# Layer-0 edge scores on the vector engine: the per-pair head reductions regrouped into half-group reductions, and the step order adjusted

A Trainium2 kernel in raw Bass, reviewed for correctness before it was run.

## The reference

~~~python
import numpy as np
import jax
import jax.numpy as jnp
def _softmax(x, axis=-1):
    return jax.nn.softmax(x, axis=axis)
def _gelu(x):
    return jax.nn.gelu(x, approximate=True)
def _silu(x):
    return jax.nn.silu(x)
def _sigmoid(x):
    return jax.nn.sigmoid(x)
def _layernorm(x, axis=-1, eps=1e-05):
    m = jnp.mean(x, axis=axis, keepdims=True)
    v = jnp.var(x, axis=axis, keepdims=True)
    return (x - m) / jnp.sqrt(v + eps)
def _scatter_add(tgt, idx, src, axis=0):
    return tgt.at[idx].add(src)
def _segment_sum(src, seg, n):
    return jax.ops.segment_sum(src, seg, n)
kernel_name = 'mk_gnn_resnorm_d4_gnn_r32_dba441'
def setup_inputs(seed: int=0):
    np.random.seed(seed)
    _w = jnp.asarray
    def _rec_inputs():
        import jax
        import jax.numpy as jnp
        _gk = jax.random.key(seed)
        x = -0.0003713 + 1 * jax.random.normal(jax.random.fold_in(_gk, 1), (3125, 256), jnp.float32)
        _s = jax.random.randint(jax.random.fold_in(_gk, 2), (25000,), 0, 3125, jnp.int32)
        _d = jax.random.randint(jax.random.fold_in(_gk, 3), (25000,), 0, 3125, jnp.int32)
        _loop = jnp.arange(3125, dtype=jnp.int32)
        src = jnp.concatenate([_s, _d, _loop])
        dst = jnp.concatenate([_d, _s, _loop])
        _o = jnp.argsort(dst, stable=True)
        src = src[_o]
        dst = dst[_o]
        edge_attr_3 = -1.09012e-05 + 0.99985 * jax.random.normal(jax.random.fold_in(_gk, 12), (53125, 3), jnp.float32)
        return (x, src, dst, edge_attr_3)
    x, src, dst, edge_attr_3 = _rec_inputs()
    def _L0_gnn_setup():
        import jax, jax.numpy as jnp
        import numpy as np
        N = 50000
        E = 12500
        IN = 256
        H = 8
        D = 32
        EF = 3
        key = jax.random.key(seed)
        ks = jax.random.split(key, 8)
        x = jax.random.normal(ks[0], (N, IN), dtype=jnp.float32)
        edge_index = jax.random.randint(ks[1], (2, E), 0, N, dtype=jnp.int64)
        edge_attr = jax.random.normal(ks[2], (E, EF), dtype=jnp.float32)
        W = jax.random.normal(ks[3], (H * D, IN), dtype=jnp.float32) * np.float32(np.sqrt(2.0 / (IN + H * D)))
        a_src = jax.random.normal(ks[4], (H, D), dtype=jnp.float32) * np.float32(np.sqrt(2.0 / (H + D)))
        a_dst = jax.random.normal(ks[5], (H, D), dtype=jnp.float32) * np.float32(np.sqrt(2.0 / (H + D)))
        edge_W = jax.random.normal(ks[6], (H * D, EF), dtype=jnp.float32) * np.float32(np.sqrt(2.0 / (EF + H * D)))
        edge_b = jnp.zeros((H * D,), dtype=jnp.float32)
        bias = jnp.zeros((H * D,), dtype=jnp.float32)
        return {'x': x, 'W': W, 'a_src': a_src, 'a_dst': a_dst, 'edge_W': edge_W, 'edge_b': edge_b, 'bias': bias, 'edge_attr': edge_attr, 'edge_index': edge_index}
    _L0_gnn_all = _L0_gnn_setup()
    _L0_gnn_in = {k: v for k, v in _L0_gnn_all.items() if k in ('W', 'a_src', 'a_dst', 'edge_W', 'edge_b', 'bias')}
    del _L0_gnn_all
    def _L1_gnn_setup():
        import jax, jax.numpy as jnp
        import numpy as np
        N_NODES = 50000
        N_EDGES = 25000
        D_IN = 256
        D_HID = 256
        D_OUT = 256
        def _sage_conv(x, src, dst, Wl, bl, Wr, num_nodes):
            msg = x[src]
            agg = jax.ops.segment_sum(msg, dst, num_segments=num_nodes)
            deg = jax.ops.segment_sum(jnp.ones((src.shape[0],), x.dtype), dst, num_segments=num_nodes)
            mean = agg / jnp.maximum(deg, 1.0)[:, None]
            return jnp.einsum('nd,od->no', mean, Wl) + bl + jnp.einsum('nd,od->no', x, Wr)
        key = jax.random.key(seed)
        ks = jax.random.split(key, 12)
        x = jax.random.normal(ks[0], (N_NODES, D_IN), dtype=jnp.float32)
        edge_index = jax.random.randint(ks[1], (2, N_EDGES), 0, N_NODES, dtype=jnp.int32)
        def lin(k, dout, din):
            return jax.random.normal(k, (dout, din), dtype=jnp.float32) * (1.0 / np.sqrt(din))
        return {'x': x, 'edge_index': edge_index, 'W1l': lin(ks[2], D_HID, D_IN), 'b1l': jnp.zeros((D_HID,), jnp.float32), 'W1r': lin(ks[3], D_HID, D_IN), 'W2l': lin(ks[4], D_HID, D_HID), 'b2l': jnp.zeros((D_HID,), jnp.float32), 'W2r': lin(ks[5], D_HID, D_HID), 'W3l': lin(ks[6], D_OUT, D_HID), 'b3l': jnp.zeros((D_OUT,), jnp.float32), 'W3r': lin(ks[7], D_OUT, D_HID)}
    _L1_gnn_all = _L1_gnn_setup()
    _L1_gnn_in = {k: v for k, v in _L1_gnn_all.items() if k in ('W1l', 'b1l', 'W1r', 'W2l', 'b2l', 'W2r', 'W3l', 'b3l', 'W3r')}
    del _L1_gnn_all
    def _L2_gnn_setup():
        import jax, jax.numpy as jnp
        import numpy as np
        N_NODES = 50000
        N_EDGES = 25000
        D_IN = 256
        D_OUT = 256
        key = jax.random.key(seed)
        k1, k2, k3, k4 = jax.random.split(key, 4)
        x = jax.random.normal(k1, (N_NODES, D_IN), dtype=jnp.float32)
        edge_index = jax.random.randint(k2, (2, N_EDGES), 0, N_NODES, dtype=jnp.int64)
        glorot = (6.0 / (D_IN + D_OUT)) ** 0.5
        W = jax.random.uniform(k3, (D_OUT, D_IN), minval=-glorot, maxval=glorot, dtype=jnp.float32)
        b = jnp.zeros((D_OUT,), dtype=jnp.float32)
        return {'x': x, 'edge_index': edge_index, 'W': W, 'b': b}
    _L2_gnn_all = _L2_gnn_setup()
    _L2_gnn_in = {k: v for k, v in _L2_gnn_all.items() if k in ('W', 'b')}
    del _L2_gnn_all
    def _L3_gnn_setup():
        import jax, jax.numpy as jnp
        import numpy as np
        N_NODES = 10000
        N_EDGES = 10000
        FEA = 256
        HID = 256
        HEADS = 4
        ODIM = HID // HEADS
        NEG_SLOPE = 0.2
        def _gat_layer(x, W, al, ar, b, src, dst):
            n = x.shape[0]
            z = (x @ W).reshape(n, HEADS, ODIM)
            el = jnp.sum(z * al, axis=-1)
            er = jnp.sum(z * ar, axis=-1)
            e = jax.nn.leaky_relu(el[src] + er[dst], negative_slope=NEG_SLOPE)
            e_max = jax.ops.segment_max(e, dst, num_segments=n)
            ex = jnp.exp(e - e_max[dst])
            denom = jax.ops.segment_sum(ex, dst, num_segments=n)
            alpha = ex / denom[dst]
            msg = z[src] * alpha[:, :, None]
            out = jax.ops.segment_sum(msg, dst, num_segments=n)
            out = out + x.reshape(n, HEADS, ODIM)
            out = out + b.reshape(HEADS, ODIM)
            out = jax.nn.elu(out)
            return out.reshape(n, HID)
        key = jax.random.key(seed)
        ks = jax.random.split(key, 12)
        inp = {'features': jax.random.normal(ks[0], (N_NODES, FEA), dtype=jnp.float32), 'src': jax.random.randint(ks[1], (N_EDGES,), 0, N_NODES, dtype=jnp.int32), 'dst': jax.random.randint(ks[2], (N_EDGES,), 0, N_NODES, dtype=jnp.int32), 'W0': jax.random.normal(ks[3], (FEA, HID), dtype=jnp.float32) * (1.0 / np.sqrt(FEA)), 'al0': jax.random.normal(ks[4], (HEADS, ODIM), dtype=jnp.float32) * 0.1, 'ar0': jax.random.normal(ks[5], (HEADS, ODIM), dtype=jnp.float32) * 0.1, 'b0': jnp.zeros((HID,), dtype=jnp.float32), 'W1': jax.random.normal(ks[6], (HID, HID), dtype=jnp.float32) * (1.0 / np.sqrt(HID)), 'al1': jax.random.normal(ks[7], (HEADS, ODIM), dtype=jnp.float32) * 0.1, 'ar1': jax.random.normal(ks[8], (HEADS, ODIM), dtype=jnp.float32) * 0.1, 'b1': jnp.zeros((HID,), dtype=jnp.float32)}
        return inp
    _L3_gnn_all = _L3_gnn_setup()
    _L3_gnn_in = {k: v for k, v in _L3_gnn_all.items() if k in ('W0', 'al0', 'ar0', 'b0', 'W1', 'al1', 'ar1', 'b1')}
    del _L3_gnn_all
    return {'x': x, 'src': src, 'dst': dst, 'edge_attr_3': edge_attr_3, 'L0_gnn_W': _L0_gnn_in['W'], 'L0_gnn_a_src': _L0_gnn_in['a_src'], 'L0_gnn_a_dst': _L0_gnn_in['a_dst'], 'L0_gnn_edge_W': _L0_gnn_in['edge_W'], 'L0_gnn_edge_b': _L0_gnn_in['edge_b'], 'L0_gnn_bias': _L0_gnn_in['bias'], 'L1_gnn_W1l': _L1_gnn_in['W1l'], 'L1_gnn_b1l': _L1_gnn_in['b1l'], 'L1_gnn_W1r': _L1_gnn_in['W1r'], 'L1_gnn_W2l': _L1_gnn_in['W2l'], 'L1_gnn_b2l': _L1_gnn_in['b2l'], 'L1_gnn_W2r': _L1_gnn_in['W2r'], 'L1_gnn_W3l': _L1_gnn_in['W3l'], 'L1_gnn_b3l': _L1_gnn_in['b3l'], 'L1_gnn_W3r': _L1_gnn_in['W3r'], 'L2_gnn_W': _L2_gnn_in['W'], 'L2_gnn_b': _L2_gnn_in['b'], 'L3_gnn_W0': _L3_gnn_in['W0'], 'L3_gnn_al0': _L3_gnn_in['al0'], 'L3_gnn_ar0': _L3_gnn_in['ar0'], 'L3_gnn_b0': _L3_gnn_in['b0'], 'L3_gnn_W1': _L3_gnn_in['W1'], 'L3_gnn_al1': _L3_gnn_in['al1'], 'L3_gnn_ar1': _L3_gnn_in['ar1'], 'L3_gnn_b1': _L3_gnn_in['b1']}
def reference(x, src, dst, edge_attr_3, L0_gnn_W, L0_gnn_a_src, L0_gnn_a_dst, L0_gnn_edge_W, L0_gnn_edge_b, L0_gnn_bias, L1_gnn_W1l, L1_gnn_b1l, L1_gnn_W1r, L1_gnn_W2l, L1_gnn_b2l, L1_gnn_W2r, L1_gnn_W3l, L1_gnn_b3l, L1_gnn_W3r, L2_gnn_W, L2_gnn_b, L3_gnn_W0, L3_gnn_al0, L3_gnn_ar0, L3_gnn_b0, L3_gnn_W1, L3_gnn_al1, L3_gnn_ar1, L3_gnn_b1):
    import jax
    import jax.numpy as jnp
    def _L0_gnn_ref(x, W, a_src, a_dst, edge_W, edge_b, bias, edge_attr, edge_index):
        import jax, jax.numpy as jnp
        import numpy as np
        N = 50000
        E = 12500
        IN = 256
        H = 8
        D = 32
        EF = 3
        n = x.shape[0]
        h = (x @ W.T).reshape(n, H, D)
        src, dst = (edge_index[0], edge_index[1])
        h_src = h[src]
        h_dst = h[dst]
        alpha = jnp.einsum('ehd,hd->eh', h_src, a_src) + jnp.einsum('ehd,hd->eh', h_dst, a_dst)
        enc = jax.nn.relu(edge_attr @ edge_W.T + edge_b).reshape(-1, H, D)
        alpha = alpha + jnp.sum(enc * h_dst, axis=-1)
        alpha = jnp.where(alpha >= 0, alpha, 0.2 * alpha)
        amax = jax.ops.segment_max(alpha, dst, num_segments=n)
        ex = jnp.exp(alpha - amax[dst])
        denom = jax.ops.segment_sum(ex, dst, num_segments=n)
        attn = ex / jnp.maximum(denom[dst], 1e-10)
        out = jax.ops.segment_sum(h_src * attn[..., None], dst, num_segments=n)
        return out.reshape(n, H * D) + bias
    def _L1_gnn_ref(x, edge_index, W1l, b1l, W1r, W2l, b2l, W2r, W3l, b3l, W3r):
        import jax, jax.numpy as jnp
        import numpy as np
        N_NODES = 50000
        N_EDGES = 25000
        D_IN = 256
        D_HID = 256
        D_OUT = 256
        def _sage_conv(x, src, dst, Wl, bl, Wr, num_nodes):
            msg = x[src]
            agg = jax.ops.segment_sum(msg, dst, num_segments=num_nodes)
            deg = jax.ops.segment_sum(jnp.ones((src.shape[0],), x.dtype), dst, num_segments=num_nodes)
            mean = agg / jnp.maximum(deg, 1.0)[:, None]
            return jnp.einsum('nd,od->no', mean, Wl) + bl + jnp.einsum('nd,od->no', x, Wr)
        src, dst = (edge_index[0], edge_index[1])
        n = x.shape[0]
        h = _sage_conv(x, src, dst, W1l, b1l, W1r, n)
        h = jax.nn.relu(h)
        h = _sage_conv(h, src, dst, W2l, b2l, W2r, n)
        h = jax.nn.relu(h)
        h = _sage_conv(h, src, dst, W3l, b3l, W3r, n)
        return h
    def _L2_gnn_ref(x, edge_index, W, b):
        import jax, jax.numpy as jnp
        import numpy as np
        N_NODES = 50000
        N_EDGES = 25000
        D_IN = 256
        D_OUT = 256
        N = x.shape[0]
        loop = jnp.arange(N, dtype=edge_index.dtype)
        src = jnp.concatenate([edge_index[0], loop])
        dst = jnp.concatenate([edge_index[1], loop])
        deg = jax.ops.segment_sum(jnp.ones_like(src, dtype=x.dtype), dst, num_segments=N)
        deg_inv_sqrt = jnp.where(deg > 0, jax.lax.rsqrt(jnp.maximum(deg, 1.0)), 0.0)
        norm = deg_inv_sqrt[src] * deg_inv_sqrt[dst]
        h = jnp.einsum('nd,od->no', x, W)
        msg = h[src] * norm[:, None]
        out = jax.ops.segment_sum(msg, dst, num_segments=N) + b
        return jax.nn.relu(out)
    def _L3_gnn_ref(features, src, dst, W0, al0, ar0, b0, W1, al1, ar1, b1):
        import jax, jax.numpy as jnp
        import numpy as np
        N_NODES = 10000
        N_EDGES = 10000
        FEA = 256
        HID = 256
        HEADS = 4
        ODIM = HID // HEADS
        NEG_SLOPE = 0.2
        def _gat_layer(x, W, al, ar, b, src, dst):
            n = x.shape[0]
            z = (x @ W).reshape(n, HEADS, ODIM)
            el = jnp.sum(z * al, axis=-1)
            er = jnp.sum(z * ar, axis=-1)
            e = jax.nn.leaky_relu(el[src] + er[dst], negative_slope=NEG_SLOPE)
            e_max = jax.ops.segment_max(e, dst, num_segments=n)
            ex = jnp.exp(e - e_max[dst])
            denom = jax.ops.segment_sum(ex, dst, num_segments=n)
            alpha = ex / denom[dst]
            msg = z[src] * alpha[:, :, None]
            out = jax.ops.segment_sum(msg, dst, num_segments=n)
            out = out + x.reshape(n, HEADS, ODIM)
            out = out + b.reshape(HEADS, ODIM)
            out = jax.nn.elu(out)
            return out.reshape(n, HID)
        x = _gat_layer(features, W0, al0, ar0, b0, src, dst)
        x = _gat_layer(x, W1, al1, ar1, b1, src, dst)
        return x
    edge_index = jnp.stack([src, dst])
    x = _layernorm(x + _L0_gnn_ref(x, L0_gnn_W, L0_gnn_a_src, L0_gnn_a_dst, L0_gnn_edge_W, L0_gnn_edge_b, L0_gnn_bias, edge_attr_3, edge_index), axis=-1)
    x = _layernorm(x + _L1_gnn_ref(x, edge_index, L1_gnn_W1l, L1_gnn_b1l, L1_gnn_W1r, L1_gnn_W2l, L1_gnn_b2l, L1_gnn_W2r, L1_gnn_W3l, L1_gnn_b3l, L1_gnn_W3r), axis=-1)
    x = _layernorm(x + _L2_gnn_ref(x, edge_index, L2_gnn_W, L2_gnn_b), axis=-1)
    x = _layernorm(x + _L3_gnn_ref(x, src, dst, L3_gnn_W0, L3_gnn_al0, L3_gnn_ar0, L3_gnn_b0, L3_gnn_W1, L3_gnn_al1, L3_gnn_ar1, L3_gnn_b1), axis=-1)
    return x
_drawn_inputs = setup_inputs
def setup_inputs(seed=0):
    import zlib
    import numpy as np
    out = dict(_drawn_inputs(seed))
    spreads = {'L0_gnn_edge_b': (0.0, 0.1),
     'L0_gnn_bias': (0.0, 0.1),
     'L1_gnn_b1l': (0.0, 0.1),
     'L1_gnn_b2l': (0.0, 0.1),
     'L1_gnn_b3l': (0.0, 0.1),
     'L2_gnn_b': (0.0, 0.1),
     'L3_gnn_b0': (0.0, 0.1),
     'L3_gnn_b1': (0.0, 0.1)}
    factors = {'L3_gnn_ar0': 10.519, 'L3_gnn_ar1': 13.178}
    for name, (base, spread) in spreads.items():
        noise = np.random.default_rng([zlib.crc32(name.encode()), seed]).standard_normal(out[name].shape)
        drawn = base * np.exp(spread * noise) if base else spread * noise
        out[name] = jnp.asarray(drawn.astype(out[name].dtype))
    for name, factor in factors.items():
        out[name] = (out[name] * factor).astype(out[name].dtype)
    return out
~~~

## The kernel before

This version passed the check below.

Parts that the change does not touch are left out, as marked.

~~~python
import concourse.bass as bass
from concourse import mybir
from contextlib import ExitStack
F32 = mybir.dt.float32
I32 = mybir.dt.int32
BF16 = mybir.dt.bfloat16
F16 = mybir.dt.float16
ALU = mybir.AluOpType
ACT = mybir.ActivationFunctionType
AX = mybir.AxisListType
N, E, D = 3125, 53125, 256
P = 128
FC = D // P
TILES = -(-E // P)
TILES += -TILES % 32
PAD_E = TILES * P
NPAD = -(-N // (5 * P)) * 5 * P
CW = 4 * P
CHUNKS = [(0, P)] + [(lo, CW) for lo in range(P, NPAD, CW)]
NCH = len(CHUNKS)
ROW_OF = [lo // P for lo, _ in CHUNKS]
ROWS = NPAD // P
WIDE = NPAD + P
BIG = 1.0e30
EPS = 1e-5
TW = D + 16
T = 8
NG = TILES // T
SLOTS = T + 1
LINKS = T + 2
LAYERS = [("gat_edge", 8, D + 16), ("sum", 0, D), ("sum", 0, D), ("sum", 0, D), ("sum", 0, D),
          ("gat", 4, D + 8), ("gat", 4, D + 8)]
NL = len(LAYERS)
ATT = [l for l in range(NL) if LAYERS[l][0] != "sum"]
LN_STAGES = [0, 3, 4, 6]
ROOT_STAGES = [0, 1, 2]
MEAN_LAYERS = [1, 2, 3]
FROM_ACT_STAGES = [4, 5, 6]
TO_ACT_STAGES = [5, 6]
DEN_PARTS = (range(0, 5), range(5, ROWS))
INV_BANKS = (2, 3, 4, 5, 6, 7, 2)
INDEX_LOADS = 8
LOADS = 12
LOADED = 16 * LOADS
CONSTS = 4 + 3 * 4
SUMS = [l for l in range(NL) if LAYERS[l][0] == "sum"]
STORES = [[0, 0]]
# ... lines 48 to 51 left out
SEG_LOADS = {0: 64, 5: 48, 6: 48}
SEGS = 4
ATTR = 4 * PAD_E // P
HEAD = D // 8 + 1
TABLES_ASIDE = 16 * 4
ASIDE = 16 * 3 * 4
SUM_BUFS = 4
PENS = 3 * P + 1
TQ = TILES // 4
PARTS = 3
LANDED_BEFORE = {l: 16 * T * NG // SUM_BUFS * ATT.index(l) for l in ATT}
PACK = 4
PACKS = TILES // PACK
SPAN = 36
KEYS = ROWS * SPAN
CP = 14
NCK = -(-PACKS // CP)
CC = 448
LAST_CHUNK = 232
COLUMNS = -(-N // CC) * CC
PIECES = COLUMNS // CC
FULL = CP * (NCK - 1)
PITCH = CC + SPAN
CLEARS = 7
CLEAR = PITCH // 2 // CLEARS + 1
HQ = 5
NQ = ROWS // HQ
PACKS_OF = [min(CP, PACKS - c * CP) for c in range(NCK)]
PIECE = HQ * CC // 2
HALVES = ((0, 13), (13, ROWS))
KEY_BUFS = 8
LO_TILES = 16
ADJ_STORED = 16 * NCK // 2
MORE_STEPS = 11
def is_last(g):
    return isinstance(g, int) and g == NG - 1
def gnn_program(nc, a, out, stop):
    last_stage = NL - 1 if stop is None else stop
    ctx = ExitStack()
    with ctx:
        def sb(name, shape, dt=F32):
            return ctx.enter_context(nc.sbuf_tensor(name, shape, dt))
        def sem(name):
            return ctx.enter_context(nc.semaphore(name))
# ... lines 96 to 166 left out
        enc = low[:, 4768:4768 + 4 * 8 * HEAD].rearrange("p (b t d) -> p b t d", b=2, t=2)
        prod = norm[:, 0:4 * 8 * HEAD].rearrange("p (b t d) -> p b t d", b=2, t=2)
        attr = norm[0:4 * PARTS * PARTS, 1280:1280 + T * P].bitcast(BF16).rearrange("p (b e) -> p b e", b=2)
        early = acc[:, :, :].rearrange("p f n -> p (f n)")
# ... lines 171 to 198 left out
        more_weighed = weighed[:, :, 0:SPAN]
        al = sb("al", [P, 64])
        al3 = sb("al3", [P, 64])
        pens = sb("pens", [64, 2, PENS])
# ... lines 203 to 232 left out
        ps = ctx.enter_context(nc.psum_tensor("ps", [P, 8, 512], F32))
# ... lines 234 to 258 left out
        tables = {l: nc.dram_tensor(f"table{l}", (NPAD, LAYERS[l][2]), F32, kind="Internal").ap() for l in ATT}
        scores = {l: nc.dram_tensor(f"scores{l}", (NPAD, 4 * PARTS), BF16, kind="Internal").ap() for l in (5, 6)}
        in_tiles = nc.dram_tensor("in_tiles", (NG, T * P), BF16, kind="Internal").ap()
        attr_parts = nc.dram_tensor("attr_parts", (4 * PARTS * PARTS, PAD_E), BF16, kind="Internal").ap()
        w_edge_parts = nc.dram_tensor("w_edge_parts", (PARTS, 4, D), BF16, kind="Internal").ap()
        pen_ends = nc.dram_tensor("pen_ends", (2, TILES), F32, kind="Internal").ap()
        adjacency = nc.dram_tensor("adjacency", (P, ROWS, COLUMNS + CC), F16, kind="Internal").ap()
        degree_roots = nc.dram_tensor("degree_roots", (1, NPAD), F32, kind="Internal").ap()
        inverse_degrees = nc.dram_tensor("inverse_degrees", (1, NPAD), F32, kind="Internal").ap()
        pen_rows = nc.dram_tensor("pen_rows", (TILES, PENS), F32, kind="Internal").ap()
# ... lines 269 to 276 left out
        h_ready = sem("h_ready")
        prod_ready = sem("prod_ready")
        reduced = sem("reduced")
        rows_free = sem("rows_free")
        seg_landed = [sem("seg_landed0"), sem("seg_landed1")]
# ... lines 282 to 452 left out
        def src_rows(l, par):
            W = LAYERS[l][2]
# ... lines 455 to 484 left out
        def later(g, ahead):
            return None if isinstance(g, int) and g + ahead >= NG else g + ahead
        def next_group(j, h, ahead):
            return (j + ahead) % SUM_BUFS, h + (j + ahead) // SUM_BUFS
        def pair_of(j, h):
            return j % 2, 2 * h + j // 2
        def edge_pe(pe, l, turns, sum_turns):
            mm = nc.tensor.matmul
            H = 8
            TH = T * H
# ... lines 495 to 497 left out
            def encode(m, j, h, q):
                par, turn = pair_of(j, h)
                if q == 0:
                    pe.wait_ge(attr_landed[par], 16 * (turn + 1))
                if not (q == 0 and isinstance(m, int) and m == 0):
                    pe.wait_ge(enc_copied, 4 * m + q)
                for i in range(2):
# ... lines 505 to 507 left out
            def spread(m, j, h, q):
# ... lines 509 to 511 left out
                pe.wait_ge(span_landed[q], 32 * (m + 1))
                if not (q < 2 and isinstance(m, int) and m == 0):
                    pe.wait_ge(prod_ready, 4 * m + q - 1)
                for i in range(2):
                    k = 2 * q + i
                    ins = mm(h_ps[q % 2][:, i, :], edge_turned[:, par, k, :], spans[:, k, H:TW], start=True, stop=True)
                ins.then_inc(h_ready, 1)
            def turn_scores(n):
                if not (isinstance(n, int) and n == 0):
                    pe.wait_ge(resc_copied, n)
                wait_alone(pe, al_ready, n + 1)
# ... lines 523 to 530 left out
            def sum_tiles(par, b, ks):
# ... lines 532 to 534 left out
                return ins
            def sums(g, b, half, ks):
                if ks[0] == 0:
                    pe.wait_ge(onehot_ready, g + 1)
                pe.wait_ge(msg_ready, 2 * g + half + 1)
                return sum_tiles(b % 2, b, ks)
            def turned(par):
# ... lines 542 to 544 left out
            def turn_sums(g, b):
                par = b % 2
                pe.wait_ge(node_copied, g + 1)
                if not (isinstance(g, int) and g == 0):
                    pe.wait_ge(windows_done, g)
                turned(par).then_inc(sum_ready, 1)
# ... lines 551 to 630 left out
        SUM_ORDER = [(0, q) for q in range(NQ - 1)] + [(1, q) for q in range(NQ - 2)] + [(0, NQ - 1), (1, NQ - 2), (1, NQ - 1)]
        SUM_ORDER += [(c, q) for c in range(2, PIECES) for q in range(NQ)]
        USED_AT = {of: i + 1 for i, of in enumerate(SUM_ORDER)}
# ... lines 634 to 670 left out
        def gat_pe(pe, l, turns, sum_turns):
            mm = nc.tensor.matmul
            H = 4
            TH = T * H
# ... lines 675 to 690 left out
            def rescales(n, par):
                if not (isinstance(n, int) and n == 0):
                    pe.wait_ge(rescaled, ag + n)
                wait_alone(pe, ex_ready, ag + n + 1)
                mm(gat_resc_ps, head_any[:, :], resc_by_f[par][:, :], start=True, stop=True).then_inc(resc_ready, 1)
            def sum_tiles(par, b, ks):
# ... lines 697 to 699 left out
                return ins
            def sums(g, b, half, ks):
                if ks[0] == 0:
                    pe.wait_ge(onehot_ready, ag + g + 1)
                pe.wait_ge(msg_ready, 2 * (ag + g) + half + 1)
                return sum_tiles(b % 2, b, ks)
            def turned(par):
# ... lines 707 to 753 left out
        def node_pe(pe, s):
# ... lines 755 to 768 left out
            def denominators(part):
                H = 9 if s == 0 else LAYERS[s][1]
# ... lines 771 to 773 left out
            def factors(i):
# ... lines 775 to 783 left out
                H = LAYERS[s][1]
# ... lines 785 to 788 left out
            def inverse_rows(i):
                H = LAYERS[s][1]
# ... lines 791 to 853 left out
            if s in ATT:
                for half in range(2):
                    denominators(half)
                for i in range(2):
                    inverse_rows(i)
# ... lines 859 to 890 left out
        def edge_act(act, l):
            H = 8
            TH = T * H
            def hot(g, par, half):
                if half == 0:
                    if isinstance(g, int) and g == 0:
                        act.wait_ge(consts, CONSTS)
                        act.wait_ge(tables_aside, TABLES_ASIDE)
                        act.wait_ge(aside, ASIDE)
                    else:
                        act.wait_ge(windows_done, g - 1)
                for k in range(4 * half, 4 * half + 4):
                    ins = nc.scalar.activation(edge_hot[par][:, k, :], iota[:, 0:P], ACT.Abs, scale=-1.0,
                                               bias=local[:, bass.ds(g * T + k, 1)])
                if half == 1:
                    ins.then_inc(hot_step, 1)
                    act.wait_ge(hot_step, g + 1)
                    nc.scalar.activation(edge_hot[par], edge_hot[par], ACT.Relu, scale=-1.0, bias=unit[:, :]).then_inc(onehot_ready, 1)
            def encoded(m, q):
                at = 4 * m + q
                act.wait_ge(enc_ready, at + 1)
                if not (isinstance(at, int) and at < 2):
                    act.wait_ge(prod_ready, at - 1)
                nc.scalar.activation(enc[:, q % 2, :, :].rearrange("p t (h d) -> p t h d", h=H)[:, :, :, 1:HEAD],
                                     enc_ps.rearrange("p t (h d) -> p t h d", h=H), ACT.Relu).then_inc(enc_copied, 1)
# ... lines 916 to 930 left out
            def rescale_node(g, par):
                node = act.value_load(base[0:1, bass.ds(g, 1)], min_val=0, max_val=N)
                if isinstance(g, int) and g == 0:
                    act.wait_ge(acc_cleared, 1)
                act.wait_ge(resc_copied, g + 1)
# ... lines 936 to 980 left out
        def gat_act(act, l):
            H = 4
            TH = T * H
# ... lines 984 to 1000 left out
            def near_group(n, par):
                if not (isinstance(n, int) and n < 2):
                    act.wait_ge(er_ready, gl + n - 1)
                nc.scalar.activation(near[:, par, :, :], near_all[:, bass.ds(n * T, T), :], ACT.Copy).then_inc(near_copied, 1)
# ... lines 1005 to 1050 left out
        def node_act(act, s):
# ... lines 1052 to 1075 left out
            def middle(i):
                if s not in FROM_ACT_STAGES or i >= NCH:
                    return
                lo, n = CHUNKS[i]
                if s == 4:
                    if i == 0:
                        act.wait_ge(layer_added, len(SUMS))
                    elif i > 1:
                        act.wait_ge(u_turned, lb + i - 1)
                    for f in range(FC):
                        ins = nc.scalar.activation(u[i % 2][:, f, 0:n], acc[:, f, lo:lo + n], ACT.Relu, bias=bias[:, 4, f:f + 1])
                else:
                    act.wait_ge(to_act, NCH * TO_ACT_STAGES.index(s) + i + 1)
                if s in (5, 6):
                    nc.scalar.activation(t[i % 2][:, :, 0:n], chunk_in(s, i)[:, :, 0:n], ACT.Relu, scale=-1.0).then_inc(below_ready, 1)
                    act.wait_ge(below_ready, NCH * (s - 5) + i + 1)
                    ins = nc.scalar.activation(t[i % 2][:, :, 0:n], t[i % 2][:, :, 0:n], ACT.Exp, scale=-1.0)
                ins.then_inc(from_act, 1)
            def roots_out(i):
                lo, n = CHUNKS[i]
                if s in ROOT_STAGES and not last:
                    act.wait_ge(root_ready, NCH * ROOT_STAGES.index(s) + i + 1)
                    for f in range(FC):
                        ins = nc.scalar.activation(acc[:, f, lo:lo + n], ps[:, 4 + f, 0:n], ACT.Identity,
                                                   bias=bias[:, s + 1, f:f + 1])
                    ins.then_inc(root_held, 1)
            def rows_out(i, half):
                banks = row_banks(i, s, last)
                cut = (len(banks) + 1) // 2
                if half == 0:
                    tables_stored(act, cb + i - 2)
                for b, held in banks[:cut] if half == 0 else banks[cut:]:
                    act.wait_ge(row_ready, rb + ROW_OF[i] + held[-1] + 1)
                    to = tb(w, (cb + i) % 2)[:, held[0]:held[-1] + 1, :]
                    of = ps[:, b, 0:len(held) * w].rearrange("p (k w) -> p k w", k=len(held))
                    if s == 3:
                        at = ROW_OF[i] + held[0]
                        ins = nc.scalar.activation(to[:, 0, :], of[:, 0, :], ACT.Copy, scale=root_of_degree[:, at:at + 1])
                    else:
                        ins = nc.scalar.activation(to, of, ACT.Copy)
                    ins.then_inc(row_out, len(held))
            if s in ATT:
                for i, (lo, n) in enumerate(CHUNKS):
                    act.wait_ge(inv_turned, NCH * ATT.index(s) + i + 1)
                    nc.scalar.activation(den[0:LAYERS[s][1], lo:lo + n], ps[0:LAYERS[s][1], INV_BANKS[i], 0:n], ACT.Copy).then_inc(inv_rows, 1)
            if s == 0:
                act.wait_ge(degree_out, 2)
                nc.scalar.activation(root_of_degree[:, :], root_of_degree[:, :], ACT.Sqrt).then_inc(degree_root, 1)
            middle(0)
            if s == NL - 1:
                for x in range(NCH + 2):
                    middle(x + 1)
                    if 0 <= x - 1 < NCH:
                        deviations(x - 1)
                    if x >= 2:
                        normed_out(x - 2)
            elif s in LN_STAGES:
                for x in range(NCH + 1):
                    if x < NCH:
                        deviations(x)
                    middle(x + 1)
                    if x >= 1:
                        roots_out(x - 1)
                        rows_out(x - 1, 0)
                        rows_out(x - 1, 1)
                    if x < NCH:
                        copy_back(x)
            else:
                for i in range(NCH):
                    roots_out(i)
                    rows_out(i, 0)
                    middle(i + 1)
                    rows_out(i, 1)
        def edge_dve(dve, l, ch, turns, sum_turns):
            V = nc.vector
            H = 8
            TH = T * H
            HL = 4 * LINKS
            node_reg = dve.alloc_register(f"node{l}")
            grid = lambda x: x[:, 0:TH].rearrange("p (t h) -> p t h", h=H)
            def turned_hots(x, j, h):
                par, turn = pair_of(j, h)
                dve.wait_ge(high_landed[par], 16 * (turn + 1))
                V.tensor_scalar(edge_turned[:, par, :, :].rearrange("p t e -> p (t e)"), high_row[:, par, :], rank[:, 0:1],
                                None, ALU.is_equal).then_inc(edge_turned_ready, 1)
            def products(m, q):
                at = 4 * m + q
                dve.wait_ge(enc_copied, at + 1)
                dve.wait_ge(h_ready, at + 1)
                V.tensor_tensor(prod[:, q % 2, :, :], enc[:, q % 2, :, :], h_ps[q % 2], ALU.mult).then_inc(prod_ready, 1)
            def reductions(m, q):
                if q == 0 and not (isinstance(m, int) and m == 0):
                    dve.wait_ge(al_ready, m)
                dve.wait_ge(prod_ready, 4 * m + q + 1)
                V.tensor_reduce(grid(al)[:, 2 * q:2 * q + 2, :], prod[:, q % 2, :, :].rearrange("p t (h d) -> p t h d", h=H),
                                AX.X, ALU.add).then_inc(reduced, 1)
            def edge_scores(n, b, h):
                dve.wait_ge(reduced, 4 * n + 4)
                rows_landed(dve, l, b, h)
                ch.then(V.tensor_tensor(al3[:, 0:TH].rearrange("p (b t h) -> p t b h", b=2, t=T), al[:, 0:TH].rearrange("p (t b h) -> p t b h", b=2, t=T),
                                        src_rows(l, b)[:, :, 0:H].rearrange("p t (b h) -> p t b h", b=2), ALU.add))
                V.scalar_tensor_tensor(al3[:, 0:TH], al3[:, 0:TH], 0.2, al3[:, 0:TH], ALU.mult, ALU.max).then_inc(al_ready, 1)
            def scans(n, j, h):
                par, turn = pair_of(j, h)
                tables_landed(dve, l, par, turn)
                dve.wait_ge(alT_ready, n + 1)
                aT, pn = alT_ps[0:TH, :], pens[0:TH, par, 0:P + 1]
                V.tensor_tensor_scan(fwd[0:TH, :], pn[:, 0:P], aT, -BIG, ALU.add, ALU.max)
                V.tensor_tensor_scan(bwd[0:TH, ::-1], pn[:, 1:P + 1][:, ::-1], aT[:, ::-1], -BIG, ALU.add,
                                     ALU.max).then_inc(scans_ready, 1)
            def carry(n, par):
                dve.wait_ge(scans_ready, n + 1)
                ch.done(V.transpose(ends_row.rearrange("p h s -> p s h")[:, 1:T + 1, :], walks[0:TH, P - 1:P + 31]))
                ch.then(V.tensor_tensor(segmax[0:TH, :], fwd[0:TH, :], bwd[0:TH, :], ALU.max))
                pr = edge_pen_row[0:34, par, :, :].rearrange("p h s -> p (h s)")
                ends = ends_row[0:34, :, :].rearrange("p h s -> p (h s)")
                V.tensor_tensor_scan(linked[0:34, 0:HL], pr, ends, -BIG, ALU.add, ALU.max)
                ch.then(V.tensor_tensor_scan(linked[0:34, HL:2 * HL][:, ::-1], pr[:, ::-1], ends[:, ::-1], -BIG, ALU.add, ALU.max))
                V.tensor_copy(ends_row[0:34, :, 0:1], linked[0:34, 0:HL].rearrange("p (h s) -> p h s", h=4)[:, :, T:T + 1])
                into = linked[:, :].rearrange("p (j x) -> p j x", j=2)[:, :, 0:HL].rearrange("p j (h s) -> p j s h", h=4)
                return ch.done(V.transpose(carry_of[:, :].rearrange("p (j t h) -> p j t h", j=2, h=4), into[:, :, 0:T, :]))
            def maxima(n, par, carried_at):
                ch.wait(carried_at)
                for j in range(2):
                    ch.then(V.scalar_tensor_tensor(segmax[0:TH, :], pens[0:TH, par, P + 1 + j * P:2 * P + 1 + j * P],
                                                   carry_of[:, 33 * j:33 * j + 1], segmax[0:TH, :], ALU.add, ALU.max))
                V.tensor_tensor(shifted[0:TH, :], alT_ps[0:TH, :], segmax[0:TH, :], ALU.subtract)
                V.tensor_scalar(rescale[:, :], carry_of[:, 0:1], segmax[:, 0:1], 0.0, ALU.subtract, ALU.min).then_inc(shift_ready, 1)
                dve.sem_inc(seg_free, 1)
            def messages(g, b, half):
                if half == 0:
                    dve.wait_ge(ex_ready, g + 1)
                x = src_rows(l, b)[:, 4 * half:4 * half + 4, :]
                z = x[:, :, H:TW].rearrange("p t (h d) -> p t h d", h=H)[:, :, :, 1:HEAD]
                V.tensor_tensor(z, z, x[:, :, 0:H].unsqueeze(3).broadcast_to([P, 4, H, D // H]), ALU.mult).then_inc(msg_ready, 1)
            def add_window(node, par):
                dwin = den[0:H + 1, bass.ds(node, P)]
                V.tensor_tensor(dwin, dwin, edge_den_ps, ALU.add)
                win = acc[:, :, bass.ds(node, P)]
                return V.tensor_tensor(win, win, edge_out_ps.rearrange("p (f n) -> p f n", f=FC), ALU.add)
            def add_group(g, par):
                node = V.value_load(base[0:1, bass.ds(g, 1)], min_val=0, max_val=N)
                dve.wait_ge(added, g + 1)
                dve.wait_ge(rescaled, g + 1)
                dve.wait_ge(sum_ready, g + 1)
                add_window(node, par).then_inc(added, 1)
                def window(w):
                    for k in range(T):
                        ins = V.tensor_scalar(edge_hot[par][:, k, :], iota[:, bass.ds(w * P, P)],
                                              local[:, bass.ds(g * T + k, 1)], None, ALU.is_equal)
                    ins.then_inc(more_ready, 1)
                    start = V.value_load(base[0:1, bass.ds(g, 1)], min_val=0, max_val=N)
                    dve.reg_mov(node_reg, start + w * P)
                    dve.wait_ge(more_nodes, sum_turns.now() + 1)
                    V.tensor_copy(edge_sums[:, par, 0:D].rearrange("p (h d) -> p h d", h=H),
                                  edge_node_ps[:, H:TW].rearrange("p (h d) -> p h d", h=H)[:, :, 1:HEAD])
                    V.tensor_copy(edge_sums[:, par, D:D + 9], edge_node_ps[:, 0:9]).then_inc(more_copied, 1)
                    sum_turns.next()
                    dve.wait_ge(more_summed, turns.now() + 1)
                    add_window(V.snap(node_reg, min_val=0, max_val=N), par).then_inc(more_added, 1)
                    dve.wait_ge(more_added, turns.now() + 1)
                    turns.next()
                further_windows(dve, windows[0:1, bass.ds(g, 1)], T, window)
                dve.sem_inc(windows_done, 1)
                dve.sem_inc(rows_free, 1)
            def step(g, h, j):
                n = None if is_last(g) else g + 1
                m = None if n is None or is_last(n) else n + 1
                of_n, of_x = next_group(j, h, 1), next_group(j, h, 3)
                messages(g, j, 0)
                if m is not None and not is_last(m):
                    turned_hots(m + 1, *of_x)
                if not (isinstance(g, int) and g == 0):
                    add_group(g - 1, (j - 1) % 2)
                if m is not None:
                    products(m, 0)
                if n is not None:
                    edge_scores(n, *of_n)
                messages(g, j, 1)
                if m is not None:
                    reductions(m, 0)
                if n is not None:
                    scans(n, *of_n)
                if m is not None:
                    products(m, 1)
                if n is not None:
                    carried_at = carry(n, of_n[0] % 2)
                if m is not None:
                    reductions(m, 1)
                    products(m, 2)
                if n is not None:
                    maxima(n, of_n[0] % 2, carried_at)
                if m is not None:
                    reductions(m, 2)
                    products(m, 3)
                    reductions(m, 3)
            V.memset(linked[:, :], 0.0)
            ch.then(V.memset(ends_row[:, :, :], -BIG))
            turned_hots(0, 0, 0)
            for q in range(4):
                products(0, q)
                reductions(0, q)
            turned_hots(1, 1, 0)
            turned_hots(2, 2, 0)
            products(1, 0)
            edge_scores(0, 0, 0)
            reductions(1, 0)
            scans(0, 0, 0)
            products(1, 1)
            carried_at = carry(0, 0)
            reductions(1, 1)
            products(1, 2)
            maxima(0, 0, carried_at)
            reductions(1, 2)
            products(1, 3)
            reductions(1, 3)
            ch.flat()
            gat_loop(dve, step, ch, EDGE_STEPS)
            add_group(NG - 1, 1)
        def adjacency_dve(dve):
            V = nc.vector
            def lo_hots(b):
                if b > 1:
                    dve.wait_ge(key_used, LO_TILES * (b - 1))
                V.tensor_tensor(lo_hot[b % 2], iota_lo[:, :, :],
                                lo_of[:, b * LO_TILES:(b + 1) * LO_TILES].unsqueeze(1).broadcast_to([P, P, LO_TILES]),
                                ALU.is_equal).then_inc(lo_made, 1)
            lo_hots(0)
            for t in range(TILES):
                if t % LO_TILES == LO_TILES // 2 and t // LO_TILES + 1 < TILES // LO_TILES:
                    lo_hots(t // LO_TILES + 1)
                if t >= KEY_BUFS:
                    dve.wait_ge(key_used, t - KEY_BUFS + 1)
                V.tensor_scalar(key_hot[t % KEY_BUFS], iota16[:, :], key[:, t:t + 1], None, ALU.is_equal).then_inc(key_made, 1)
        def sum_dve(dve, l, turns, sum_turns, more_turns):
            V = nc.vector
            mean = l in MEAN_LAYERS
            before = PIECES * (l - 1)
            if l == MEAN_LAYERS[0]:
                dve.wait_ge(norm_loaded, 16)
            elif not mean:
                dve.wait_ge(norm_loaded, 32)
            def self_loops(c):
                for q in loop_rows(c):
                    dve.wait_ge(piece_landed[q], 16 * (before + c + 1))
                    for i in range(HQ):
                        at = P * (HQ * q + i)
                        lo, hi = max(at, CC * c), min(at + P, CC * (c + 1))
                        if lo < hi:
                            of_tile = ring[q][:, i, lo - CC * c:hi - CC * c]
                            ins = V.tensor_tensor(of_tile, of_tile, ident16[:, lo - at:hi - at], ALU.add)
                    ins.then_inc(loops_added, 1)
            if not mean:
                self_loops(0)
            for c in range(PIECES):
                if not mean and c + 1 < PIECES:
                    self_loops(c + 1)
                of = slice(CC * c, CC * (c + 1))
                dve.wait_ge(piece_used, NQ * before + USED_AT[c, NQ - 1])
                summed = chunk_ps[c % 2]
                if before + c > 0:
                    dve.wait_ge(window_added, before + c)
                of_nodes = norm[:, of].unsqueeze(1).broadcast_to([P, FC, CC])
                if mean:
                    V.tensor_tensor(weighed, summed, of_nodes, ALU.mult).then_inc(window_weighed, 1)
                    dve.wait_ge(window_weighed, PIECES * MEAN_LAYERS.index(l) + c + 1)
                    V.tensor_tensor(acc[:, :, of], acc[:, :, of], weighed, ALU.add).then_inc(window_added, 1)
                else:
                    V.tensor_tensor(acc[:, :, of], summed, of_nodes, ALU.mult).then_inc(window_added, 1)
            dve.wait_ge(window_added, before + PIECES)
            def window(w):
                steps = [0]
                def then(ins):
                    steps[0] += 1
                    ins.then_inc(more_step, 1)
                    dve.wait_ge(more_step, more_turns.now() * MORE_STEPS + steps[0])
                of_w = iota[:, bass.ds(w, 1)]
                flags, j_of, at_of = more_key_hot[:, 0, 0:2 * PACKS].bitcast(F32), more_at[:, 0:1].bitcast(I32), more_at[:, 1:2].bitcast(I32)
                then(V.tensor_scalar(flags, more_upto[:, :], of_w, None, ALU.is_lt))
                then(V.tensor_reduce(more_at[:, 2:3], flags, AX.X, ALU.add))
                then(V.tensor_copy(j_of, more_at[:, 2:3]))
                dve.sem_inc(passed, 1)
                j = V.value_load(j_of[0:1, :], min_val=0, max_val=PACKS - 1)
                turn, back, keys = more_at[:, 2:3], more_at[:, 3:4], more_at[:, 4:8]
                early_by, late_by = more_at[:, 8:12], more_at[:, 12:16]
                then(V.tensor_tensor(turn, of_w, more_before[:, bass.ds(j, 1)], ALU.subtract))
                then(V.tensor_scalar(back, turn, -float(SPAN), None, ALU.mult))
                then(V.tensor_scalar(keys, off[:, bass.ds(j * PACK, PACK)], back, None, ALU.add))
                V.tensor_scalar(early_by, keys, 0.0, 4.0 * KEYS, ALU.is_lt, ALU.mult)
                then(V.tensor_scalar(late_by, keys, float(SPAN), float(KEYS), ALU.is_ge, ALU.mult))
                then(V.tensor_scalar(keys, in_row[:, bass.ds(j * PACK, PACK)], back, None, ALU.add))
                then(V.tensor_tensor(keys, keys, early_by, ALU.add))
                V.tensor_tensor(keys, keys, late_by, ALU.add)
                then(V.scalar_tensor_tensor(at_of, turn, float(SPAN), pack[:, bass.ds(j, 1)], ALU.mult, ALU.add))
                for k in range(PACK):
                    V.tensor_scalar(more_key_hot[:, k, :], iota16[:, :], keys[:, k:k + 1], None, ALU.is_equal)
                V.tensor_tensor(more_lo_hot, iota16[:, 0:P].unsqueeze(1).broadcast_to([P, PACK, P]),
                                lo_of[:, bass.ds(j * PACK, PACK)].unsqueeze(2).broadcast_to([P, PACK, P]), ALU.is_equal).then_inc(more_ready, 1)
                at = V.value_load(at_of[0:1, :], min_val=0, max_val=N)
                dve.wait_ge(more_nodes, sum_turns.now() + 1)
                for h, (lo, hi) in enumerate(HALVES):
                    ins = V.tensor_copy(more_adj[:, lo * SPAN:hi * SPAN], more_adj_ps[:, h, 0:(hi - lo) * SPAN])
                ins.then_inc(more_copied, 1)
                sum_turns.next()
                dve.wait_ge(more_summed, turns.now() + 1)
                win = acc[:, :, bass.ds(at, SPAN)]
# ... lines 1382 to 1389 left out
        def gat_dve(dve, l, ch, turns, sum_turns):
            V = nc.vector
            H = 4
            TH = T * H
            HL = H * LINKS
            ag, gl = NG * ATT.index(l), NG * (l - 5)
            node_reg = dve.alloc_register(f"node{l}")
            grid = lambda x: x[:, 0:TH].rearrange("p (t h) -> p t h", h=H)
            def turned_hots(n, j, h):
                tables_landed(dve, l, j, h)
                V.tensor_scalar(turned_hot[:, j % 2, :, :].rearrange("p t e -> p (t e)"), gat_high[j], rank[:, 0:1],
                                None, ALU.is_equal).then_inc(turned_hot_ready, 1)
            def edge_scores(n, b, h):
                dve.wait_ge(er_ready, gl + n + 1)
                ch.then(V.tensor_reduce(grid(al), er_ps.rearrange("p t k h -> p t h k"), AX.X, ALU.add))
                rows_landed(dve, l, b, h)
                ch.then(V.tensor_tensor(grid(al), grid(al), src_rows(l, b)[:, :, D:D + H], ALU.add))
                V.scalar_tensor_tensor(al3[:, 0:TH], al[:, 0:TH], 0.2, al[:, 0:TH], ALU.mult, ALU.max).then_inc(al_ready, 1)
            def scans(n, j):
                dve.wait_ge(alT_ready, ag + n + 1)
                aT, pn = alT_ps[0:TH, :], gat_pens[j][0:TH, 0:P + 1]
# ... lines 1411 to 1424 left out
            def maxima(n, at, carried_at):
# ... lines 1426 to 1432 left out
                dve.sem_inc(seg_free, 1)
            def messages(g, b, half):
                if half == 0:
                    dve.wait_ge(ex_ready, ag + g + 1)
                x = src_rows(l, b)[:, 4 * half:4 * half + 4, :]
                V.tensor_tensor(x[:, :, 0:D].rearrange("p t (h d) -> p t h d", h=H), x[:, :, 0:D].rearrange("p t (h d) -> p t h d", h=H),
                                gat_ex_ps[b % 2][:, 4 * half:4 * half + 4, :].unsqueeze(3).broadcast_to([P, 4, H, D // H]), ALU.mult).then_inc(msg_ready, 1)
            def rescale_node(g, par, node):
                dve.wait_ge(resc_ready, ag + g + 1)
# ... lines 1442 to 1477 left out
            def step(g, h, j):
                n, m, p = later(g, 1), later(g, 2), later(g, 3)
                of_n, of_m, of_p = (next_group(j, h, k) for k in (1, 2, 3))
                first = isinstance(g, int) and g == 0
                messages(g, j, 0)
                if not first:
                    before, count = node_of(g - 1), windows_of(g - 1)
                    add_group(g - 1, (j - 1) % 2, before, count)
                if n is not None:
                    scans(n, of_n[0])
                messages(g, j, 1)
                node = node_of(g)
# ... lines 1490 to 1502 left out
            edge_scores(0, 0, 0)
            scans(0, 0)
            maxima(0, 0, carry(0, 0))
            edge_scores(1, 1, 0)
# ... lines 1507 to 1510 left out
        def node_dve(dve, s, ch):
            V = nc.vector
# ... lines 1513 to 1515 left out
            H = 9 if s == 0 else LAYERS[s][1]
# ... lines 1517 to 1640 left out
        def _(sp):
# ... lines 1642 to 1722 left out
            def edge_tables(x, h, par):
                early = isinstance(x, int) and x < 2
                if isinstance(x, int) and x == 0:
                    high_of(0, 0)
                    high_of(1, 1)
# ... lines 1728 to 1749 left out
            for l in ATT:
# ... lines 1751 to 1753 left out
                def seg(g, j, l=l, H=H):
                    done = NG * ATT.index(l) + 2
                    sp.wait_ge(seg_free, done if isinstance(g, int) else done - SEGS + g + 1)
                    sp.dma_start(gat_high[j], in_tiles[bass.ds(g, 1), :].partition_broadcast(P)).then_inc(gat_seg_landed[j], 16)
                    sp.dma_start(gat_pens[j][0:T * H, :],
# ... lines 1759 to 1909 left out
        def _(dve):
            V = nc.vector
# ... lines 1912 to 2029 left out
EDGE_STEPS = 4 * 7
GAT_STEPS = 4 * 8
INS = (["xT", "src_idx", "dst_idx", "base_row", "biases", "w_edge", "attrT"] + [f"w_table{s}" for s in range(NL)]
       + ["w_root1", "w_root2", "w_root3"] + [f"{n}{s}" for s in (0, 5, 6) for n in ("w_out", "score_cols")]
       + ["dst_groups", "dst_seg", "last_row", "pack_row", "last_pack_row"])
def lay_out(x, src, dst, edge_attr_3, **w):
# ... lines 2036 to 2055 left out
    A = {k: np.asarray(z) for k, z in w.items()}
# ... lines 2057 to 2069 left out
STOP = None
def kernel(**inputs):
# ... lines 2072 to 2077 left out
    for name in INS:
        arr = np.ascontiguousarray(o[name])
        arrays[f"in_{name}"] = arr
        args[name] = nc.dram_tensor(f"in_{name}", arr.shape, mybir.dt.from_np(arr.dtype), kind="ExternalInput").ap()
    out = nc.dram_tensor("out_x", (NPAD, D), F32, kind="ExternalOutput").ap()
# ... lines 2083 to 2086 left out
~~~

## The change

The edge layer multiplies encoded attributes by gathered rows two tiles at a time and then sums each head. The change sums four tiles in one `tensor_reduce` over both halves of `prod`, so each group of eight tiles needs two reductions instead of four. The products and reductions are re-interleaved with the scans, carry and maxima so that the vector engine keeps independent work between a producer and its consumer. The waits on `prod_ready` and `reduced` are rescaled to the new counts.

~~~diff
--- before.py
+++ after.py
@@ -1162,16 +1162,16 @@
                 at = 4 * m + q
                 dve.wait_ge(enc_copied, at + 1)
                 dve.wait_ge(h_ready, at + 1)
                 V.tensor_tensor(prod[:, q % 2, :, :], enc[:, q % 2, :, :], h_ps[q % 2], ALU.mult).then_inc(prod_ready, 1)
-            def reductions(m, q):
-                if q == 0 and not (isinstance(m, int) and m == 0):
+            def reductions(m, half):
+                if half == 0 and not (isinstance(m, int) and m == 0):
                     dve.wait_ge(al_ready, m)
-                dve.wait_ge(prod_ready, 4 * m + q + 1)
-                V.tensor_reduce(grid(al)[:, 2 * q:2 * q + 2, :], prod[:, q % 2, :, :].rearrange("p t (h d) -> p t h d", h=H),
+                dve.wait_ge(prod_ready, 4 * m + 2 * half + 2)
+                V.tensor_reduce(grid(al)[:, 4 * half:4 * half + 4, :], prod.rearrange("p b t (h d) -> p (b t) h d", h=H),
                                 AX.X, ALU.add).then_inc(reduced, 1)
             def edge_scores(n, b, h):
-                dve.wait_ge(reduced, 4 * n + 4)
+                dve.wait_ge(reduced, 2 * n + 2)
                 rows_landed(dve, l, b, h)
                 ch.then(V.tensor_tensor(al3[:, 0:TH].rearrange("p (b t h) -> p t b h", b=2, t=T), al[:, 0:TH].rearrange("p (t b h) -> p t b h", b=2, t=T),
                                         src_rows(l, b)[:, :, 0:H].rearrange("p t (b h) -> p t b h", b=2), ALU.add))
                 V.scalar_tensor_tensor(al3[:, 0:TH], al3[:, 0:TH], 0.2, al3[:, 0:TH], ALU.mult, ALU.max).then_inc(al_ready, 1)
@@ -1252,44 +1252,41 @@
                 if n is not None:
                     edge_scores(n, *of_n)
                 messages(g, j, 1)
                 if m is not None:
-                    reductions(m, 0)
+                    products(m, 1)
                 if n is not None:
                     scans(n, *of_n)
                 if m is not None:
-                    products(m, 1)
+                    reductions(m, 0)
                 if n is not None:
                     carried_at = carry(n, of_n[0] % 2)
                 if m is not None:
-                    reductions(m, 1)
                     products(m, 2)
                 if n is not None:
                     maxima(n, of_n[0] % 2, carried_at)
                 if m is not None:
-                    reductions(m, 2)
                     products(m, 3)
-                    reductions(m, 3)
+                    reductions(m, 1)
             V.memset(linked[:, :], 0.0)
             ch.then(V.memset(ends_row[:, :, :], -BIG))
             turned_hots(0, 0, 0)
-            for q in range(4):
-                products(0, q)
-                reductions(0, q)
+            for half in range(2):
+                products(0, 2 * half)
+                products(0, 2 * half + 1)
+                reductions(0, half)
             turned_hots(1, 1, 0)
             turned_hots(2, 2, 0)
             products(1, 0)
             edge_scores(0, 0, 0)
+            products(1, 1)
+            scans(0, 0, 0)
             reductions(1, 0)
-            scans(0, 0, 0)
-            products(1, 1)
             carried_at = carry(0, 0)
-            reductions(1, 1)
             products(1, 2)
             maxima(0, 0, carried_at)
-            reductions(1, 2)
             products(1, 3)
-            reductions(1, 3)
+            reductions(1, 1)
             ch.flat()
             gat_loop(dve, step, ch, EDGE_STEPS)
             add_group(NG - 1, 1)
         def adjacency_dve(dve):
~~~

## The check

The check is the build for the chip, then a run in the instruction-level simulator with its race detector on. The run must end, and the outputs must be finite and agree with the reference within bounds. The ways it can end:

A. it passes
B. a data race: two accesses to the same memory (SBUF, PSUM or DRAM) that nothing orders, a PSUM bank conflict among them
C. a semaphore race: a wait that different increments can meet, or an increment or clear that is not ordered with a wait and can change what the wait sees
D. deadlock or hang: instructions wait on each other for ever, whether the build finds the cycle, the simulator stops, or the run times out
E. NaN or inf turns up in an output or on the way
F. wrong values: finite, but they differ from the reference by more than the check allows
G. a read of memory that was never written or still holds another tile's data, or an access out of bounds
H. the build refuses the kernel: no space, an operand or instruction that the hardware rules do not allow, or a check of the builder such as low-precision accumulation
I. the chip stops the program with an error

## The review, before the run

**Counts.** `products` still adds one to `prod_ready` per q, so PE `spread` (`4 * m + q - 1`) and ACT `encoded` (`at - 1`) see the same values as before. `reductions(m, half)` waits for `4 * m + 2 * half + 2`. That is 4m+2 after q=0,1 and 4m+4 after q=2,3, which is right for the RAW on `prod`. `reduced` now rises by two per group, and `edge_scores` waits for `2 * n + 2`. At step 0, n=1 needs 4, and the prologue supplies 4. No other wait on `reduced` is visible. The chain count stays at 7 per step (1 + 4 + 2), matching `EDGE_STEPS = 4 * 7`.

**Indices.** `prod` is [P, 2, 2, 264], because HEAD is 33. The strides merge, so `(b t)` gives four tiles of 8×33. For half 0, b·2+t is tiles 0..3; for half 1 it is tiles 4..7. Both match `4 * half:4 * half + 4`. The 1056 columns end before `attr` at 1280. The sums over d are the same, so numerics do not change.

**`al` reuse.** `reductions(m, 0)` still waits for `al_ready >= m`, and `edge_scores(m-1)` comes earlier in both prologue and step. This is safe.

**Deadlock.** `products(m, 1)` now precedes `scans(n)`. It needs `enc_copied` and `h_ready` at 4m+2. The producers of those wait on `prod_ready` up to 4m and on PSUM reuse, not on `scans_ready` or `reduced` in the visible code. `al_ready` for `turn_scores(n)` and `msg_ready` for `sums` are still raised earlier. No cycle is found.

**`prod` reuse, the least trusted place.** The old code alternated buffers. `reductions(q)` read one half, and `reductions(q+1)` then waited for the `prod_ready` of `products(q+1)`, issued after that read. With in-order completion, this ordered the read before `products(q+2)` overwrote it. Two buffers with one q per reduction supplied the WAR ordering without a dedicated wait.

Each reduction now reads both halves, so that slack is gone.
- Prologue: `reductions(0, 0)` reads `prod[:, 0:2]`, and the next instruction, `products(0, 2)`, writes `prod[:, 0]`. It waits only for `enc_copied >= 3` and `h_ready >= 3`. Those depend on `prod_ready >= 1`, which `products(0, 0)` gave. Nothing waits for `reduced >= 1`.
- Prologue again: `reductions(0, 1)`, two `turned_hots` on DMA semaphores, then `products(1, 0)` writes `prod[:, 0]`. Its producers need `prod_ready >= 3`.
- Step boundary: `reductions(m, 1)` is last. The next step's `messages`, `turned_hots` and `add_group` wait on earlier work (`ex_ready`, `sum_ready`, `rescaled`, `added`) before `products(m+1, 0)` overwrites `prod[:, 0]`.
- Mid-step is covered: `ch.then` in `carry` is issued after `reductions(m, 0)` and waited for before `products(m, 2)`.

Whether program order alone suffices is the question. The skill's VectorE page says the DRAIN is no visibility fence, but its measured staleness is RAW, so silicon may well tolerate this WAR.

The kernel's own style suggests that the detector does not. In `sum_dve`, `dve.wait_ge(window_added, before + c)` protects the single `weighed` buffer from exactly this adjacent same-engine WAR. In `window`, the `then` on `late_by` serves only the following overwrite of `keys`. A double-buffered `prod` between strictly alternating vector instructions has the same purpose. No unordered same-engine WAR is visible in the version that passed.

A `dve.wait_ge(reduced, ...)` before `products(m, 0)` and `products(m, 2)` would close it: 2m and 2m+1 respectively. Values would very likely be right without it, so the expected symptom is a race report on `norm`/`prod` early in layer 0.

Chances: A 35, B 55, C 2, D 3, E 0.5, F 1.5, G 1, H 1.5, I 0.5.

Forecast: B

## The result

The version failed with a data race.

~~~text
RaceCondition: Single-core race (core 0)
WRITE(norm) without proper synchronization with prior op READ(norm) which is DVE instruction #544, but this WRITE is only synchronized with DVE instructions through #543.
Prior Instruction I-30323 : DVE TensorReduce wait:S[prod_ready]>=2 out=[dt.float32@al_set:[[64, 128], [1, 32]]] in=[dt.float32@norm_set:[[3200, 128], [33, 32], [1, 33]]] op=AluOpType.add axis=AxisListType.X  update:S[reduced]++1
Current Instruction I-30326 : DVE TensorTensor wait:S[h_ready]>=3 out=[dt.float32@norm_set:[[3200, 128], [1, 528]]] in=[dt.float32@rT_set+4768:[[6400, 128], [1, 528]], dt.float32@ps_set:[[4096, 128], [512, 2], [1, 264]]] op=AluOpType.mult  update:S[prod_ready]++1
~~~

## The repair

A later version passed the same check. Against the failing version:

~~~diff
--- before.py
+++ after.py
@@ -1156,18 +1156,20 @@
             def turned_hots(x, j, h):
                 par, turn = pair_of(j, h)
                 dve.wait_ge(high_landed[par], 16 * (turn + 1))
                 V.tensor_scalar(edge_turned[:, par, :, :].rearrange("p t e -> p (t e)"), high_row[:, par, :], rank[:, 0:1],
                                 None, ALU.is_equal).then_inc(edge_turned_ready, 1)
             def products(m, q):
                 at = 4 * m + q
                 dve.wait_ge(enc_copied, at + 1)
                 dve.wait_ge(h_ready, at + 1)
+                if q % 2 == 0 and not (q == 0 and isinstance(m, int) and m == 0):
+                    dve.wait_ge(reduced, 2 * m + q // 2)
                 V.tensor_tensor(prod[:, q % 2, :, :], enc[:, q % 2, :, :], h_ps[q % 2], ALU.mult).then_inc(prod_ready, 1)
             def reductions(m, half):
                 if half == 0 and not (isinstance(m, int) and m == 0):
                     dve.wait_ge(al_ready, m)
                 dve.wait_ge(prod_ready, 4 * m + 2 * half + 2)
                 V.tensor_reduce(grid(al)[:, 4 * half:4 * half + 4, :], prod.rearrange("p b t (h d) -> p (b t) h d", h=H),
                                 AX.X, ALU.add).then_inc(reduced, 1)
             def edge_scores(n, b, h):
                 dve.wait_ge(reduced, 2 * n + 2)
~~~

## Why

**The two instructions.** The message can be counted out to a fixed place in the prologue.

- The prior read is a `TensorReduce` waiting for `prod_ready` >= 2. In `reductions` the wait is `4 * m + 2 * half + 2`, which is 2 only for m=0, half=0. It reads `norm` as 32 rows of 33, that is 1056 elements from offset 0, which is both halves of `prod`.
- The current write is a `TensorTensor` waiting for `h_ready` >= 3. In `products` the wait is `at + 1` with `at = 4 * m + q`, so this is `products(0, 2)`. It writes 528 elements from offset 0, which is `prod[:, 0, :, :]`.

In the new prologue, `reductions(0, half)` for half 0 is followed directly by `products(0, 2)`. The second overwrites half of what the first reads.

**Why nothing orders them.** `products(0, 2)` waits for `enc_copied` >= 3 and `h_ready` >= 3. The third increment of each needs `prod_ready` >= 1: `act.wait_ge(prod_ready, at - 1)` with at=2, and `pe.wait_ge(prod_ready, 4 * m + q - 1)` with q=2. `products(0, 0)` meets that. The latest vector instruction the engine has waited for is `products(0, 1)`, through the reduction's own wait for `prod_ready` >= 2. This fits the message's "only synchronized with DVE instructions through #543", the reduction being #544. The reduction does raise `reduced`, but nothing reads that before the write.

**Why the earlier version passed.** Each reduction read one buffer, and products and reductions alternated. `reductions(0, 1)` waited for the `prod_ready` of `products(0, 1)`, which is issued after `reductions(0, 0)`. The detector counts a wait as covering every vector instruction up to the one waited for. `products(0, 2)` was therefore ordered after the read of `prod[:, 0]`, with no wait written for that purpose. Grouping two products per reduction, each reduction reading both buffers, removed this cover.

**The repair.** The diff contains only two lines, in `products`:

`if q % 2 == 0 and not (q == 0 and isinstance(m, int) and m == 0):`
`dve.wait_ge(reduced, 2 * m + q // 2)`

For m=0, q=2 this waits for `reduced` >= 1, the increment of the instruction named in the message. For q=0 it waits for 2m, the second reduction of the previous group. For q=2 it waits for 2m+1, the first reduction of the same group. Odd q needs no wait of its own, because it follows an even q in the same queue and that wait has been passed. Among even q the only exempt case is the very first product, which no reduction precedes.

The waits add no deadlock. In the prologue and in `step`, the reduction that gives each value stands earlier in the same queue. The lines are a cure in the detector's terms: they order the overwrite after the read has completed, rather than hide the report.

**What is not settled.** Only one pair is reported. No wait on `reduced` orders `products(1, 0)` after `reductions(0, 1)`, nor, at the step boundary, the next step's `products` of q=0 after `reductions(m, 1)`. Other waits may still order them. `spread` reads `edge_turned`, so if its left-out lines wait for the `edge_turned_ready` of `turned_hots(1, 1, 0)`, which is issued after `reductions(0, 1)`, then `h_ready` carries that order to `products(1, 0)`. The order of the tensor engine's steps, also left out, may do the same at the step boundary. No run shows a report at either place. Whether the q=2 wait is needed where `carry` stands between depends on what `ch` does, and its definition is left out. The runs do not say whether the output of the failing version was wrong.

## On a chip

Probably only the checker objects, but nothing shown settles it. The Trainium skill's VectorE page says that the next op does not start until the pipeline has emptied, though it notes that an op that is not held starts earlier. The same-engine staleness it reports is of a read after a write, and it measures no overwrite of data that an earlier vector instruction is still reading.

## The review in hindsight

The review named the cause, the exact pair and the letter. The deciding step was tracing what `products(0, 2)` waits for: `enc_copied >= 3` and `h_ready >= 3`, which "depend on `prod_ready >= 1`", and "Nothing waits for `reduced >= 1`." The tool reports that pair.

It also explained why the alternating version was covered. It judged that program order does not suffice for the detector by pointing at `dve.wait_ge(window_added, before + c)` in a version that passed. Its proposed waits, 2m and 2m+1 on `reduced`, are the ones the repair adds.

One statement was firmer than its support: "Mid-step is covered: `ch.then` in `carry` is issued after `reductions(m, 0)` and waited for". That rests on the definition of `ch`, which is left out. The run does not contradict it, and the forecast did not depend on it. The second prologue place and the step boundary that it lists as open also rest on left-out lines, and the run does not confirm them.

## What to carry to other kernels

When a change merges several reads of a double buffer into one read of both halves, look again for what orders the next overwrite after that read. In the alternating form the cover came from a wait written for another purpose, and it went when the order changed. The race detector does not accept program order between two compute instructions on the vector engine as that ordering. Where no explicit drain stands between the two, trace the waits of the overwriting instruction and of the instructions before it in its queue, and those of the instructions that meet them, back to the reading engine, and check whether any of them leads to the read itself or to a compute instruction that engine issued after it; a `sem_inc` issued after the read is not enough by itself.
